# A change to a kernel

A Trainium2 kernel in Tile for eight cores. Each change is traced through the code before it is run; then its result is given, and at the end why.

## The inputs

From the reference program:

~~~python
kernel_name = 'mk_adaln_d1_jaxref_r8_ce9e51'
~~~

The reference program's inputs, by name, type and shape, before any split over the cores:

~~~text
L0_attn_x: bfloat16 [8, 512, 128]
L0_attn_W_in: bfloat16 [256, 128]
L0_attn_W_state: bfloat16 [128, 128]
L0_attn_W_dt: bfloat16 [128, 128]
L0_attn_b_dt: bfloat16 [128]
L0_attn_A_log: bfloat16 [128]
L0_attn_W_C: bfloat16 [128, 128]
L0_attn_D: bfloat16 [128]
L0_attn_W_out: bfloat16 [128, 128]
L0_ffn_Wq: bfloat16 [128, 128]
L0_ffn_bq: bfloat16 [128]
L0_ffn_Wk: bfloat16 [128, 128]
L0_ffn_bk: bfloat16 [128]
L0_ffn_Wv: bfloat16 [128, 128]
L0_ffn_bv: bfloat16 [128]
L0_ffn_Wo: bfloat16 [128, 128]
L0_ffn_bo: bfloat16 [128]
L0_ffn_Wg: bfloat16 [128, 8]
L0_ffn_bg: bfloat16 [8]
L0_ffn_W1: bfloat16 [8, 128, 512]
L0_ffn_b1: bfloat16 [8, 512]
L0_ffn_W2: bfloat16 [8, 512, 128]
L0_ffn_b2: bfloat16 [8, 128]
L0_ffn_g1: bfloat16 [128]
L0_ffn_be1: bfloat16 [128]
L0_ffn_g2: bfloat16 [128]
L0_ffn_be2: bfloat16 [128]
L0_c: bfloat16 [8, 128]
L0_wmod: bfloat16 [128, 768]
~~~

## The kernel

This version passes the check below.

~~~python
import numpy as np
import ml_dtypes
from concourse import mybir
import concourse.bass as bass
from concourse.libnrt import PhysicalAddress, logical_to_physical_core_id
from concourse.replica_groups import get_dma_mask_from_physical
BF = mybir.dt.bfloat16
F32 = mybir.dt.float32
I32 = mybir.dt.int32
AX = mybir.AxisListType
ACT = mybir.ActivationFunctionType
ALU = mybir.AluOpType
PE_, ACT_, DVE_ = mybir.EngineType.PE, mybir.EngineType.Activation, mybir.EngineType.DVE
PSUM = bass.MemoryType.PSUM
def input_shard_spec():
    all8 = ("core_a", "core_b", "hbm")
    return {"L0_attn_x": (all8, None, None), "L0_c": (all8, None)}
def _consts():
    ident = np.eye(128, dtype=np.float32)
    hm = (np.arange(128)[:, None] % 32 // 8 == np.arange(4)[None, :]).astype(np.float32)
    sw = np.eye(128, dtype=np.float32)[np.arange(128) ^ 4]
    h16 = (np.arange(128)[:, None] // 8 == np.arange(16)[None, :]).astype(np.float32)
    last = (np.arange(128) == 127).astype(np.float32)[:, None]
    c1 = np.eye(128, dtype=np.float32)
    c1[127, :] = -1.0
    c1[:, 127] = 0.0
    c = np.arange(512)
    tok = (c // 256) * 256 + 2 * (c % 128) + (c % 256) // 128
    i = np.arange(128) % 8
    inv = (1.0 / 10000.0 ** (np.arange(0, 8, 2, dtype=np.float32) / 8)).astype(np.float32)
    ang = tok[None, :].astype(np.float32) * inv[i % 4][:, None]
    cos = np.cos(ang)
    sin = np.sin(ang) * np.where(i < 4, -1.0, 1.0)[:, None]
    guard = np.concatenate([h16 @ h16.T, np.ones((128, 128)), h16], axis=1)
    return (
        guard.astype(ml_dtypes.bfloat16),
        np.concatenate([ident, hm, 1.0 - last, last, c1, sw], axis=1).astype(ml_dtypes.bfloat16),
        np.stack([cos, sin], axis=1).reshape(128, 1024).astype(ml_dtypes.bfloat16),
    )
def kernel(tc, ins, outs):
    nc = tc.nc
    out = outs[0]
    I = ins
    EPS = 1e-5
    SAFE = 75.0
    SPMAX = float(np.log(np.expm1(10.0)))
    c_guard, c_small, c_rope = _consts()
    d_guard = nc.inline_tensor(c_guard, name="cst_guard")
    d_small = nc.inline_tensor(c_small, name="cst_small")
    d_rope = nc.inline_tensor(c_rope, name="cst_rope")
    with (
        tc.sbuf_pool(name="w", bufs=1) as wp,
        tc.sbuf_pool(name="pp", bufs=14) as pp,
        tc.sbuf_pool(name="hp", bufs=3) as hp,
        tc.psum_pool(name="big", bufs=3) as big,
        tc.psum_pool(name="av", bufs=1) as avp,
        tc.psum_pool(name="ms", bufs=1) as ms,
    ):
        def W(shape, dt, name):
            return wp.tile(shape, dt, name=name)
        def chain(shape, dt, name, h):
            return (avp, ms)[h].tile(shape, dt, name=name, tag=("av", "m")[h])
        x_sb = W([128, 2, 2, 128], BF, "x_sb")
        xv = I["L0_attn_x"][0].rearrange("(h p t) d -> p h t d", h=2, p=128)
        cs = W([128, 390], BF, "cs")
        win = W([128, 2, 128], BF, "win")
        wraw = W([128, 3, 128], BF, "wraw")
        wout = W([128, 128], BF, "wout")
        wmod = W([128, 768], BF, "wmod")
        rows = [W([3, 128], BF, "rowsA"), W([4, 128], BF, "rowsB"), W([4, 128], BF, "rowsC")]
        ccol = W([128, 1], BF, "ccol")
        nc.sync.dma_start(x_sb[:, 0], xv[:, 0])
        nc.scalar.dma_start(ccol[:], I["L0_c"][:, :].rearrange("o d -> d o"))
        nc.scalar.dma_start(cs[:], d_small[:, :])
        nc.scalar.preload_act_table_set("natural_log_exp_and_others")
        nc.sync.dma_start(wmod[:], I["L0_wmod"][:, :])
        nc.sync.dma_start(wraw[:, 1], I["L0_attn_W_dt"][:, :])
        nc.sync.dma_start(win[:, 0], I["L0_attn_W_in"][0:128, :])
        nc.sync.dma_start(wraw[:, 0], I["L0_attn_W_state"][:, :])
        nc.sync.dma_start(win[:, 1], I["L0_attn_W_in"][128:256, :])
        nc.sync.dma_start(x_sb[:, 1], xv[:, 1])
        RN = [
            ["L0_attn_b_dt", "L0_attn_A_log", "L0_attn_D"],
            ["L0_ffn_bq", "L0_ffn_bk", "L0_ffn_bv", "L0_ffn_bo"],
            ["L0_ffn_g1", "L0_ffn_be1", "L0_ffn_g2", "L0_ffn_be2"],
        ]
        for k in (0, 2, 1):
            tile_, names = rows[k], RN[k]
            for r, nme in enumerate(names):
                nc.gpsimd.dma_start(tile_[r : r + 1, :], I[nme][:].unsqueeze(0))
        nc.sync.dma_start(wraw[:, 2], I["L0_attn_W_C"][:, :])
        nc.sync.dma_start(wout[:], I["L0_attn_W_out"][:, :])
        wqk = W([128, 2, 128], BF, "wqk")
        nc.sync.dma_start(wqk[:, 1], I["L0_ffn_Wk"][:, :])
        nc.sync.dma_start(wqk[:, 0], I["L0_ffn_Wq"][:, :])
        rope = W([128, 2, 512], BF, "rope")
        nc.sync.dma_start(rope[:], d_rope[:, :].rearrange("p (a b) -> p a b", a=2))
        wv = W([128, 128], BF, "wv")
        nc.sync.dma_start(wv[:], I["L0_ffn_Wv"][:, :])
        wo = W([128, 128], BF, "wo")
        nc.sync.dma_start(wo[:], I["L0_ffn_Wo"][:, :])
        wg = W([128, 8], BF, "wg")
        nc.sync.dma_start(wg[:], I["L0_ffn_Wg"][:, :])
        b2 = W([128, 128], BF, "b2")
        b1p = W([128, 8, 512], BF, "b1p")
        bgp = W([128, 8], BF, "bgp")
        nc.gpsimd.memset(b2[:], 0.0)
        nc.gpsimd.memset(bgp[:], 0.0)
        w1 = W([128, 8, 512], BF, "w1")
        w2 = W([128, 8, 4, 128], BF, "w2")
        for q in range(2):
            nc.sync.dma_start(w1[:, 4 * q : 4 * q + 4], I["L0_ffn_W1"][4 * q : 4 * q + 4].rearrange("e d f -> d e f"))
        ident = cs[:, 0:128]
        eps_t = W([128, 1], F32, "eps_t")
        nc.vector.memset(eps_t[:], EPS)
        euler = W([128, 2], F32, "euler")
        nc.gpsimd.memset(euler[:], float(np.e))
        mhalf = W([128, 2], F32, "mhalf")
        nc.vector.memset(mhalf[:], -0.5)
        nc.vector.memset(b1p[:, 0:7], 0.0)
        nc.gpsimd.memset(b1p[:, 7], 0.0)
        def ln_mv(src_aps, nm):
            n = len(src_aps)
            st = W([128, n, 6], F32, nm + "_st")
            mv = W([128, n, 2], F32, nm + "_mv")
            for t, s in enumerate(src_aps):
                nc.vector.bn_stats(st[:, t], s)
            for t in range(n):
                nc.vector.bn_aggr(mv[:, t], st[:, t])
            return mv
        def ln_rstd_act(mv, nm):
            n = mv.shape[1]
            r = W([128, n], F32, nm + "_r")
            lv = W([128, n], F32, nm + "_lv")
            nc.scalar.activation(lv[:], mv[:, :, 1], ACT.Ln, bias=eps_t[:])
            nc.scalar.activation(r[:], lv[:], ACT.Exp, scale=-0.5)
            return r
        def ln_rstd_pool(mv, nm):
            n = mv.shape[1]
            r = W([128, n], F32, nm + "_r")
            lv = W([128, n], F32, nm + "_lv")
            nc.vector.tensor_scalar(lv[:], mv[:, :, 1], EPS, None, ALU.add)
            nc.gpsimd.tensor_tensor(r[:], lv[:], mhalf[:, 0:n], ALU.pow)
            return r
        def ln_stats(src_aps, nm, pool_pow):
            mv = ln_mv(src_aps, nm)
            return mv, (ln_rstd_pool if pool_pow else ln_rstd_act)(mv, nm)
        def clampg(dst, src, n, nm):
            a = W([128, n], F32, nm + "_a")
            nc.vector.scalar_tensor_tensor(a[:], src, -1.0, src, ALU.mult, ALU.max)
            s = W([128, n], F32, nm + "_s")
            nc.vector.tensor_scalar(s[:], src, 0.0, 2.0, ALU.is_ge, ALU.mult)
            nc.vector.tensor_scalar(s[:], s[:], -1.0, None, ALU.add)
            nc.vector.scalar_tensor_tensor(dst, a[:], 0.25, s[:], ALU.max, ALU.mult)
        hT = W([128, 4, 128], BF, "hT")
        h2T = W([128, 4, 128], BF, "h2T")
        qT = W([128, 512], BF, "qT")
        kT = W([128, 512], BF, "kT")
        x2 = W([128, 4, 128], F32, "x2")
        hs = W([128, 512], BF, "hs")
        KM = [W([128, 4, 256], BF, f"KM{h}") for h in range(2)]
        vaug = W([128, 4, 16, 9], BF, "vaug")
        xn = W([128, 4, 128], BF, "xn")
        xn2 = W([128, 4, 128], BF, "xn2")
        sc = W([128, 1], BF, "sc")
        ce = W([128, 2], F32, "ce")
        mod = W([128, 6], F32, "mod")
        ca1 = W([128, 1], F32, "ca1")
        cb1 = W([128, 1], F32, "cb1")
        wT = W([128, 4, 128], BF, "wT")
        A = W([128, 2, 128], BF, "A")
        col = W([128, 11], F32, "col")
        c_bdt, c_alog, c_D, _, _, c_bv, c_bo, c_g1, c_be1, c_g2, c_be2 = [col[:, k : k + 1] for k in range(11)]
        colb = W([128, 3], BF, "colb")
        rt = W([128, 4], F32, "rt")
        nrate = W([128, 1], F32, "nrate")
        hmask = W([128, 6], F32, "hmask")
        woT = W([128, 2, 128], BF, "woT")
        ga = W([128, 1], F32, "ga")
        wos = W([128, 128], BF, "wos")
        wqr = W([128, 2, 128], BF, "wqr")
        MM = W([128, 128], BF, "MM")
        w1p = W([128, 8, 512], BF, "w1p")
        bqr = W([128, 2], F32, "bqr")
        V_ = nc.vector
        S_ = nc.scalar
        T_ = nc.tensor
        def bt(shape, dt, name):
            return big.tile(shape, dt, name=name, tag="b")
        def columns(k):
            n = (3, 4, 4)[k]
            c0 = (0, 3, 7)[k]
            colps = bt([128, n], BF, f"colps{k}")
            T_.transpose(colps[:], rows[k][:], ident[0:n, 0:n])
            V_.tensor_copy(col[:, c0 : c0 + n], colps[:])
            return colps
        def apply_ln(dst, src, mv, r, h):
            for t in range(2):
                V_.tensor_scalar(dst[:, 2 * h + t], src[t], mv[:, t, 0:1], r[:, t : t + 1], ALU.subtract, ALU.mult)
        def transpose2(src, name, h):
            tp = chain([128, 2, 128], BF, f"{name}{h}", h)
            for t in range(2):
                T_.transpose(tp[:, t], src[:, 2 * h + t], ident)
            return tp
        class Half:
            def __init__(self, h):
                self.h = h
                self.sl = slice(256 * h, 256 * h + 256)
            def w(self, nm, dt=F32):
                return W([128, 256], dt, f"{nm}{self.h}")
            def stats1(self):
                self.xs = [x_sb[:, self.h, t] for t in range(2)]
                self.mv = ln_mv(self.xs, f"ln1_{self.h}")
            def rstd1_ln(self):
                self.r = W([128, 2], F32, f"ln1_{self.h}_r")
                self.lv = W([128, 2], F32, f"ln1_{self.h}_lv")
                S_.activation(self.lv[:], self.mv[:, :, 1], ACT.Ln, bias=eps_t[:])
            def rstd1_exp(self):
                S_.activation(self.r[:], self.lv[:], ACT.Exp, scale=-0.5)
            def norm1(self):
                apply_ln(xn, self.xs, self.mv, self.r, self.h)
                self.tp = transpose2(xn, "tp", self.h)
            def modulate1(self):
                dst = hT[:, 2 * self.h : 2 * self.h + 2]
                if self.h == 0:
                    V_.tensor_scalar(dst, self.tp[:], ca1[:], mod[:, 0:1], ALU.mult, ALU.add)
                else:
                    S_.activation(dst, self.tp[:], ACT.Identity, bias=mod[:, 0:1], scale=ca1[:])
                self.pz = bt([128, 4, 256], F32, f"pz{self.h}")
            def mm(self, slot, w_):
                T_.matmul(self.pz[:, slot], lhsT=w_, rhs=hT[:, 2 * self.h : 2 * self.h + 2].rearrange("d t p -> d p t"), start=True, stop=True)
            def xd_(self):
                self.xd = self.w("xd")
                V_.tensor_scalar(self.xd[:], self.pz[:, 0], c_bdt, SPMAX, ALU.add, ALU.min)
            def gs_(self):
                self.gs = self.w("gs", BF)
                V_.tensor_scalar(self.gs[:], self.pz[:, 3], -40.0, None, ALU.max)
            def decay(self, between=None):
                xe = self.w("xe")
                S_.activation(xe[:], self.xd[:], ACT.Exp)
                S_.activation(self.xd[:], xe[:], ACT.Ln, bias=1.0)
                if between:
                    between()
                self.dc = self.w("dc")
                S_.activation(self.dc[:], self.xd[:], ACT.Exp, scale=nrate[:])
            def silu_act(self, k):
                if k == 0:
                    self.sx = [self.w("eg"), self.w("lg"), self.w("sg0", BF)]
                    S_.activation(self.sx[0][:], self.gs[:], ACT.Exp, scale=-1.0)
                elif k == 1:
                    S_.activation(self.sx[1][:], self.sx[0][:], ACT.Ln, bias=1.0)
                else:
                    S_.activation(self.sx[2][:], self.sx[1][:], ACT.Exp, scale=-1.0)
            def silu_mul(self):
                self.sg = self.w("sg", BF)
                V_.tensor_tensor(self.sg[:], self.sx[2][:], self.gs[:], ALU.mult)
            def nb_(self):
                self.nb = self.w("nb")
                V_.scalar_tensor_tensor(self.nb[:], self.dc[:], -1.0, self.pz[:, 2], ALU.add, ALU.mult)
            def scan(self):
                V_.tensor_tensor_scan(hs[:, self.sl], self.dc[:], self.nb[:], 0.0 if self.h == 0 else hs[:, 255:256], ALU.mult, ALU.subtract)
            def py_(self):
                self.py = chain([128, 256], F32, f"py{self.h}", self.h)
                T_.matmul(self.py[:], lhsT=wT[:, 3], rhs=hs[:, self.sl], start=True, stop=True)
            def out_z(self):
                self.z = self.w("z", BF)
                V_.tensor_tensor(self.z[:], self.sg[:], self.py[:], ALU.mult)
            def out_po(self):
                z = self.z
                po = chain([128, 2, 128], F32, f"po{self.h}", self.h)
                zv = z[:].rearrange("d (p t) -> d t p", t=2)
                for t in range(2):
                    T_.matmul(po[:, t], lhsT=hT[:, 2 * self.h + t], rhs=woT[:, 1], start=True, stop=False)
                    T_.matmul(po[:, t], lhsT=zv[:, t], rhs=woT[:, 0], start=False, stop=True)
                self.po = po
            def resid(self):
                h = self.h
                V_.tensor_tensor(x2[:, 2 * h : 2 * h + 2], self.po[:], x_sb[:, h], ALU.add)
                self.x2s = [x2[:, 2 * h + t] for t in range(2)]
                self.mv2 = ln_mv(self.x2s, f"ln2_{h}")
            def rstd2(self):
                self.r2 = (ln_rstd_pool if self.h else ln_rstd_act)(self.mv2, f"ln2_{self.h}")
            def norm2(self):
                h = self.h
                apply_ln(xn2, self.x2s, self.mv2, self.r2, h)
                self.tq = transpose2(xn2, "tq", h)
            def modulate2(self):
                h = self.h
                tq = self.tq
                V_.tensor_scalar(h2T[:, 2 * h : 2 * h + 2], tq[:], cb1[:], mod[:, 3:4], ALU.mult, ALU.add)
            def proj(self, j, pq):
                h2f = h2T[:, 2 * self.h : 2 * self.h + 2].rearrange("p a b -> p (a b)")
                for c, w_ in enumerate((wqk[:, j], wqr[:, j])):
                    T_.matmul(pq[c], lhsT=w_, rhs=h2f, start=True, stop=True)
                setattr(self, f"pq{j}", pq)
                setattr(self, f"e{j}", W([128, 2, 256], BF, f"e{self.h}{j}"))
                setattr(self, f"t{j}", W([128, 2, 256], BF, f"t12{self.h}{j}"))
            def pbias(self, j, c):
                return (col[:, 3 + j : 4 + j], bqr[:, j : j + 1])[c]
            def evac(self, j, c):
                S_.activation(getattr(self, f"e{j}")[:, c], getattr(self, f"pq{j}")[c], ACT.Identity, bias=self.pbias(j, c))
            def turn_sb(self, j, c0, c1):
                V_.tensor_tensor(getattr(self, f"t{j}")[:, c0:c1], getattr(self, f"e{j}")[:, c0:c1], rope[:, c0:c1, self.sl], ALU.mult)
            def turn_ps(self, j, c):
                V_.scalar_tensor_tensor(getattr(self, f"t{j}")[:, c], getattr(self, f"pq{j}")[c], self.pbias(j, c), rope[:, c, self.sl], ALU.add, ALU.mult)
            def turn_sum(self, j):
                t12 = getattr(self, f"t{j}")
                V_.tensor_tensor((qT, kT)[j][:, self.sl], t12[:, 0], t12[:, 1], ALU.add)
            def rotate(self, j):
                for c in range(2):
                    self.turn_ps(j, c)
                self.turn_sum(j)
        H0, H1 = Half(0), Half(1)
        cg = W([128, 272], BF, "cg")
        h16 = W([128, 16], F32, "h16")
        nc.gpsimd.memset(vaug[:], 1.0)
        nc.sync.dma_start(b1p[127:128], I["L0_ffn_b1"][:, :].unsqueeze(0))
        nc.sync.dma_start(b2[0:8, :], I["L0_ffn_b2"][:, :])
        nc.sync.dma_start(bgp[127:128, :], I["L0_ffn_bg"][:].unsqueeze(0))
        nc.sync.dma_start(cg[:], d_guard[:, :])
        for q in range(2):
            nc.sync.dma_start(w2[:, 4 * q : 4 * q + 4], I["L0_ffn_W2"][4 * q : 4 * q + 4].rearrange("e (c p) d -> p e c d", p=128))
        def front():
            H0.stats1()
            S_.activation(ce[:, 0:1], ccol[:], ACT.Exp, scale=-1.0)
            H0.rstd1_ln()
            H0.rstd1_exp()
            V_.tensor_scalar(ce[:, 1:2], ce[:, 0:1], 1.0, None, ALU.add)
            V_.reciprocal(ce[:, 1:2], ce[:, 1:2])
            V_.tensor_tensor(sc[:], ccol[:], ce[:, 1:2], ALU.mult)
            modps = bt([128, 6], F32, "modps")
            for j in range(6):
                T_.matmul(modps[:, j : j + 1], lhsT=wmod[:, 128 * j : 128 * j + 128], rhs=sc[:], start=True, stop=True)
            tps1 = bt([128, 128], BF, "tps1")
            T_.transpose(tps1[:], wraw[:, 1], ident)
            S_.copy(wT[:, 1], tps1[:])
            H0.norm1()
            V_.tensor_copy(mod[:], modps[:])
            V_.tensor_scalar(ca1[:], mod[:, 1:2], 1.0, None, ALU.add)
            H0.modulate1()
            gav = W([128, 2], F32, "gav")
            V_.scalar_tensor_tensor(gav[:, 0:1], mod[:, 2:3], -1.0, mod[:, 2:3], ALU.mult, ALU.max)
            V_.tensor_scalar(gav[:, 1:2], mod[:, 2:3], 0.0, 2.0, ALU.is_ge, ALU.mult)
            aps1 = bt([128, 128], F32, "aps1")
            T_.matmul(aps1[:], lhsT=win[:, 0], rhs=wT[:, 1], start=True, stop=True)
            S_.copy(A[:, 1], aps1[:])
            tps0 = bt([128, 128], BF, "tps0")
            T_.transpose(tps0[:], wraw[:, 0], ident)
            S_.copy(wT[:, 0], tps0[:])
            columns(0)
            V_.tensor_scalar(gav[:, 1:2], gav[:, 1:2], -1.0, None, ALU.add)
            V_.scalar_tensor_tensor(rt[:, 0:1], c_alog, -1.0, c_alog, ALU.mult, ALU.max)
            V_.tensor_scalar(rt[:, 2:3], c_alog, 0.0, 1e-4, ALU.max, ALU.add)
            V_.scalar_tensor_tensor(ga[:], gav[:, 0:1], 0.25, gav[:, 1:2], ALU.max, ALU.mult)
            H0.mm(0, A[:, 1])
            aps0 = bt([128, 128], F32, "aps0")
            T_.matmul(aps0[:], lhsT=win[:, 0], rhs=wT[:, 0], start=True, stop=True)
            S_.activation(rt[:, 1:2], rt[:, 0:1], ACT.Exp, scale=-1.0)
            S_.copy(A[:, 0], aps0[:])
            S_.activation(rt[:, 3:4], rt[:, 1:2], ACT.Ln, bias=1.0)
            tpg = bt([128, 128], BF, "tpg")
            T_.transpose(tpg[:], win[:, 1], ident)
            H0.xd_()
            V_.tensor_copy(wT[:, 2], tpg[:])
            V_.scalar_tensor_tensor(nrate[:], rt[:, 2:3], -1.0, rt[:, 3:4], ALU.mult, ALU.subtract)
            H0.mm(2, A[:, 0])
            H1.stats1()
            H0.decay(H1.rstd1_ln)
            H1.rstd1_exp()
            H0.mm(3, wT[:, 2])
            H0.gs_()
            V_.tensor_copy(hmask[:], cs[:, 128:134])
            tpc = bt([128, 128], BF, "tpc")
            T_.transpose(tpc[:], wraw[:, 2], ident)
            columns(2)
            V_.tensor_scalar(MM[:], cs[:, 134:262], c_g1, None, ALU.mult)
            V_.tensor_copy(wT[:, 3], tpc[:])
            V_.tensor_copy(MM[:, 127:128], c_be1)
            H0.nb_()
            V_.tensor_scalar(wos[:], wout[:], ga[:], None, ALU.mult)
            H0.scan()
            for k in range(3):
                H0.silu_act(k)
            d4 = wqr[:].rearrange("p a (h two f) -> p (a h) two f", two=2, f=4)
            s4 = wqk[:].rearrange("p a (h two f) -> p (a h) two f", two=2, f=4)
            nc.gpsimd.tensor_copy(d4[:, :, 0], s4[:, :, 1])
            nc.gpsimd.tensor_copy(d4[:, :, 1], s4[:, :, 0])
            wops = bt([128, 128], BF, "wops")
            T_.transpose(wops[:], wos[:], ident)
            S_.copy(woT[:, 0], wops[:])
            S_.activation(woT[:, 1], wops[:], ACT.Copy, scale=c_D)
            H0.py_()
            H0.silu_mul()
            H1.norm1()
            H1.modulate1()
            H0.out_z()
            colpsB = columns(1)
            V_.tensor_copy(colb[:], colpsB[:, 0:3])
            H0.out_po()
            V_.tensor_scalar(cb1[:], mod[:, 4:5], 1.0, None, ALU.add)
            H0.resid()
            H1.mm(0, A[:, 1])
            H1.mm(2, A[:, 0])
            H1.mm(3, wT[:, 2])
            bqps = chain([128, 2], F32, "bqps", 1)
            T_.matmul(bqps[:], lhsT=cs[:, 262:390], rhs=colb[:, 0:2], start=True, stop=True)
            wps = [bt([128, 512], F32, "wps"), chain([128, 512], F32, "wps", 1)]
            for e in range(2):
                T_.matmul(wps[e][:], lhsT=MM[:], rhs=w1[:, e], start=True, stop=True)
            H0.rstd2()
            V_.tensor_copy(bqr[:], bqps[:])
            H1.xd_()
            H0.norm2()
            H1.gs_()
            H1.decay()
            H0.modulate2()
            H0.proj(1, [bt([128, 256], F32, f"pk0{c}")[:] for c in range(2)])
            H0.proj(0, [chain([128, 256], F32, f"pq0{c}", c)[:] for c in range(2)])
            H1.nb_()
            V_.tensor_tensor(w1p[:, 0], wps[0][:], b1p[:, 0], ALU.add)
            S_.copy(w1p[:, 1], wps[1][:])
            nc.gpsimd.tensor_tensor(w1p[96:128, 1], w1p[96:128, 1], b1p[96:128, 1], ALU.add)
            H0.evac(1, 0)
            H0.evac(1, 1)
            H0.evac(0, 1)
            H0.turn_ps(0, 0)
            H0.turn_sb(1, 0, 2)
            H0.turn_sb(0, 1, 2)
            H0.turn_sum(1)
            H0.turn_sum(0)
            mask(0, 0)
            for k in range(3):
                H1.silu_act(k)
            H1.scan()
        def front_v(h):
            pv = chain([128, 2, 128], F32, f"pv{h}", 0)
            for t in range(2):
                nc.tensor.matmul(pv[:, t], lhsT=h2T[:, 2 * h + t], rhs=wv[:], start=True, stop=True)
            nc.vector.tensor_copy(vaug[:, 2 * h : 2 * h + 2, :, 0:8], pv[:].rearrange("p t (h d) -> p t h d", d=8))
        SCL = float(1.0 / np.sqrt(8.0))
        def mask(kh, hd):
            nc.vector.tensor_scalar(KM[kh][:, hd], kT[:, 256 * kh : 256 * kh + 256], hmask[:, hd : hd + 1], None, ALU.mult)
        def heads(i):
            return [4 * (2 * (i % 2) + a) + i // 2 for a in range(2)]
        def scores(qh, kh, j, between=None):
            S = [big.tile([128, 4, 256], F32, name="s", tag="b") for _ in range(2)]
            for k2 in range(2):
                for g in range(4):
                    r = slice(32 * g, 32 * g + 32)
                    nc.tensor.matmul(S[g // 2][:, 2 * (g % 2) + k2], lhsT=KM[kh][r, j, 128 * k2 : 128 * k2 + 128], rhs=qT[r, 256 * qh : 256 * qh + 256], start=True, stop=True)
            for b in range(2):
                P[(qh, kh, 2 * j + b)] = expo(S[b])
                if between and b == 0:
                    between()
        def expo(s):
            p = pp.tile([128, 4, 256], BF, name="p", tag="p")
            nc.scalar.activation(p[:], s[:], ACT.Exp, scale=SCL)
            return p
        P = {}
        av = [avp.tile([128, 2, 16, 9], F32, name=f"av{i}", tag="av") for i in range(2)]
        def avmm(qh, i, P):
            for a in range(2):
                for t in range(2):
                    for kt in range(4):
                        nc.tensor.matmul(
                            av[qh][:, t, heads(i)[a]],
                            lhsT=P[kt // 2][:, 2 * a + kt % 2, 128 * t : 128 * t + 128],
                            rhs=vaug[:, kt, heads(i)[a]],
                            start=(kt == 0),
                            stop=(kt == 3),
                        )
        x1T = W([128, 4, 128], BF, "x1T")
        acc = W([128, 4, 128], F32, "acc")
        comb = W([128, 4, 8], F32, "comb")
        ao = W([128, 4, 128], BF, "ao")
        aoT = W([128, 4, 128], BF, "aoT")
        x1n = W([128, 4, 128], BF, "x1n")
        bo2 = W([128, 1], F32, "bo2")
        h2b = W([128, 4, 128], BF, "h2b")
        MT = W([128, 128], BF, "MT")
        wgp = W([128, 8], BF, "wgp")
        G2 = W([128, 128], F32, "G2")
        B2 = W([128, 128], F32, "B2")
        pps = None
        def prep_post():
            nonlocal pps
            pps = chain([128, 137], F32, "pps", 0)
            nc.tensor.matmul(pps[:, 0:128], lhsT=MM[:], rhs=ident, start=True, stop=True)
            nc.tensor.matmul(pps[:, 128:136], lhsT=MM[:], rhs=wg[:], start=True, stop=True)
            nc.tensor.matmul(pps[:, 136:137], lhsT=wo[:], rhs=colb[:, 2:3], start=True, stop=True)
        def prep_post_evac():
            nc.vector.tensor_copy(MT[:], pps[:, 0:128])
            nc.vector.tensor_tensor(wgp[:], pps[:, 128:136], bgp[:], ALU.add)
            nc.vector.tensor_scalar(bo2[:], pps[:, 136:137], c_bo, None, ALU.add)
        def bias_residual(h):
            for t in (2 * h, 2 * h + 1):
                nc.gpsimd.tensor_scalar(h2b[:, t], h2T[:, t], bo2[:], None, ALU.add)
        def prep_w1(*es):
            wps = [chain([128, 512], F32, "wps", k) for k in range(len(es))]
            for w_, e in zip(wps, es):
                nc.tensor.matmul(w_[:], lhsT=MM[:], rhs=w1[:, e], start=True, stop=True)
            for w_, e in zip(wps, es):
                nc.vector.tensor_tensor(w1p[:, e], w_[:], b1p[:, e], ALU.add)
        def prep_w1_in(e, h):
            wps = chain([128, 512], F32, "wps", h)
            nc.tensor.matmul(wps[:], lhsT=MM[:], rhs=w1[:, e], start=True, stop=True)
            nc.vector.tensor_tensor(w1p[:, e], wps[:], b1p[:, e], ALU.add)
        def prep_w1_act(e):
            wps = bt([128, 512], F32, "wps")
            nc.tensor.matmul(wps[:], lhsT=MM[:], rhs=w1[:, e], start=True, stop=True)
            S_.copy(w1p[:, e], wps[:])
            nc.gpsimd.tensor_tensor(w1p[96:128, e], w1p[96:128, e], b1p[96:128, e], ALU.add)
        gbr = W([128, 3, 128], F32, "gbr")
        def tail_rows():
            scb = W([128, 128], BF, "scb")
            nc.gpsimd.tensor_copy(scb[:], sc[:].to_broadcast([128, 128]))
            g2b = W([128, 2, 128], BF, "g2b")
            nc.gpsimd.tensor_copy(g2b[:, 0], c_g2.to_broadcast([128, 128]))
            nc.gpsimd.tensor_copy(g2b[:, 1], c_be2.to_broadcast([128, 128]))
            gbp = avp.tile([128, 3, 128], F32, name="gbp", tag="av")
            nc.tensor.matmul(gbp[:, 0], lhsT=scb[:], rhs=wmod[:, 640:768], start=True, stop=True)
            nc.tensor.matmul(gbp[:, 1], lhsT=g2b[:, 0], rhs=ident, start=True, stop=True)
            nc.tensor.matmul(gbp[:, 2], lhsT=g2b[:, 1], rhs=ident, start=True, stop=True)
            return gbp
        def tail_scale():
            gbc = W([128, 128], F32, "gbc")
            clampg(gbc[:], gbr[:, 0], 128, "gb")
            nc.gpsimd.tensor_tensor(G2[:], gbc[:], gbr[:, 1], ALU.mult)
            nc.gpsimd.tensor_tensor(B2[:], gbc[:], gbr[:, 2], ALU.mult)
            for t in range(4):
                nc.gpsimd.tensor_tensor(x2[:, t], x2[:, t], B2[:], ALU.add)
        cbbs = [W([128, 2, 128], BF, f"cbb{i}") for i in range(2)]
        for c_ in cbbs:
            nc.gpsimd.memset(c_[:], 0.0)
        nsafe = W([1, 1], I32, "nsafe")
        use_tm = W([128, 256], mybir.dt.uint16, "use_tm")
        nc.gpsimd.memset(use_tm[:], 0)
        ao_tm = W([128, 4, 128], BF, "ao_tm")
        nc.gpsimd.memset(ao_tm[:], 0.0)
        sq = W([128, 2, 512], BF, "sq")
        def square(j, h):
            src = (kT, qT)[j][:, 256 * h : 256 * h + 256]
            nc.gpsimd.tensor_tensor(sq[:, j, 256 * h : 256 * h + 256], src, src, ALU.mult)
        def guard():
            nc.gpsimd.tensor_copy(h16[:], cg[:, 256:272])
            nmax = W([128, 2], F32, "nmax")
            for j in range(2):
                nps = ms.tile([128, 512], F32, name=f"nps{j}", tag="m")
                nc.tensor.matmul(nps[:], lhsT=cg[:, 0:128], rhs=sq[:, j], start=True, stop=True)
                nc.vector.reduce_max(nmax[:, j : j + 1], nps[:], axis=AX.X)
                yield
            safe = W([128, 1], F32, "safe")
            nc.vector.tensor_tensor(safe[:], nmax[:, 0:1], nmax[:, 1:2], ALU.mult)
            safeb = W([128, 1], BF, "safeb")
            nc.vector.tensor_scalar(safeb[:], safe[:], 8.0 * SAFE * SAFE, None, ALU.is_le)
            yield
            cps = ms.tile([128, 1], F32, name="cps", tag="m")
            nc.tensor.matmul(cps[:], lhsT=cg[:, 128:256], rhs=safeb[:], start=True, stop=True)
            nc.vector.tensor_copy(nsafe[:], cps[0:1, :])
            yield
            yield nc.values_load(nsafe[0:1, 0:1], min_val=0, max_val=128, skip_runtime_bounds_check_because="a count of the 128 partitions")
        def attention_true_max():
            nc.vector.memset(use_tm[:], 1)
            with tc.For_i(0, 16) as hd:
                kh = W([128, 512], BF, "kh")
                nc.vector.tensor_scalar(kh[:], kT[:], h16[:, bass.ds(hd, 1)], None, ALU.mult)
                vh = W([128, 4, 8], BF, "vh")
                nc.vector.tensor_copy(vh[:], vaug[:, :, bass.ds(hd, 1), 0:8].rearrange("p a o d -> p a (o d)"))
                for qt in range(4):
                    sps = ms.tile([128, 512], F32, name=f"sps{qt}", tag="m")
                    nc.tensor.matmul(sps[:], lhsT=qT[:, 128 * qt : 128 * qt + 128], rhs=kh[:], start=True, stop=True)
                    mx = W([128, 3], F32, f"mx{qt}")
                    nc.vector.reduce_max(mx[:, 0:1], sps[:], axis=AX.X)
                    nc.vector.tensor_scalar(mx[:, 1:2], mx[:, 0:1], -SCL, None, ALU.mult)
                    pr = W([128, 4, 128], BF, f"pr{qt}")
                    nc.scalar.activation(pr[:].rearrange("p a b -> p (a b)"), sps[:], ACT.Exp, scale=SCL, bias=mx[:, 1:2], accum_out=mx[:, 2:3])
                    ptp = ms.tile([128, 4, 128], BF, name=f"ptp{qt}", tag="m")
                    for kt in range(4):
                        nc.tensor.transpose(ptp[:, kt], pr[:, kt], ident)
                    prT = W([128, 4, 128], BF, f"prT{qt}")
                    nc.vector.tensor_copy(prT[:], ptp[:])
                    ops = ms.tile([128, 8], F32, name=f"ops{qt}", tag="m")
                    for kt in range(4):
                        nc.tensor.matmul(ops[:], lhsT=prT[:, kt], rhs=vh[:, kt], start=(kt == 0), stop=(kt == 3))
                    nc.vector.reciprocal(mx[:, 0:1], mx[:, 2:3])
                    nc.vector.tensor_scalar(ao_tm[:, qt].rearrange("p (h d) -> p h d", d=8)[:, bass.ds(hd, 1)].rearrange("p o d -> p (o d)"), ops[:], mx[:, 0:1], None, ALU.mult)
        def normalise(i, between=None):
            t0 = 2 * i
            rec = W([128, 2, 16], F32, f"rec{i}")
            nc.vector.reciprocal(rec[:], av[i][:, :, :, 8])
            if between is not None:
                between()
            nc.vector.tensor_tensor(
                ao[:, t0 : t0 + 2].rearrange("p t (h d) -> p t h d", d=8),
                av[i][:, :, :, 0:8],
                rec[:].unsqueeze(3).to_broadcast([128, 2, 16, 8]),
                ALU.mult,
            )
            nc.vector.copy_predicated(
                ao[:, t0 : t0 + 2].rearrange("p t d -> p (t d)"),
                use_tm[:],
                ao_tm[:, t0 : t0 + 2].rearrange("p t d -> p (t d)"),
            )
        def top2_weights(ls, m8):
            d = W([128, 2], F32, "top_d")
            nc.vector.tensor_tensor(d[:], m8[:, :, 1], m8[:, :, 0], ALU.subtract)
            z = W([128, 2], F32, "top_z")
            nc.gpsimd.tensor_tensor(z[:], euler[:], d[:], ALU.pow)
            first = W([128, 2, 8], F32, "top_first")
            nc.vector.tensor_tensor(first[:], ls[:], m8[:, :, 0:1].to_broadcast([128, 2, 8]), ALU.is_ge)
            mk = W([128, 2, 8], F32, "mk0")
            nc.vector.tensor_tensor(mk[:], ls[:], m8[:, :, 1:2].to_broadcast([128, 2, 8]), ALU.is_ge)
            yield
            yield
            w = W([128, 2, 3], F32, "top_w")
            nc.vector.tensor_scalar(z[:], z[:], 1.0, None, ALU.add)
            nc.vector.reciprocal(w[:, :, 0], z[:])
            nc.vector.tensor_scalar(w[:, :, 1], w[:, :, 0], -1.0, 1.0, ALU.mult, ALU.add)
            nc.vector.tensor_scalar(w[:, :, 2], w[:, :, 0], 2.0, -1.0, ALU.mult, ALU.add)
            nc.vector.tensor_tensor(first[:], first[:], w[:, :, 2:3].to_broadcast([128, 2, 8]), ALU.mult)
            nc.vector.tensor_tensor(first[:], first[:], w[:, :, 1:2].to_broadcast([128, 2, 8]), ALU.add)
            nc.vector.tensor_tensor(comb[:, 0:2], mk[:], first[:], ALU.mult)
        def top2_tanh(ls, m8):
            msum = W([128, 2], F32, "msum1")
            nc.vector.tensor_tensor(msum[:], m8[:, :, 0], m8[:, :, 1], ALU.add)
            mk = W([128, 2, 8], F32, "mk1")
            nc.vector.tensor_tensor(mk[:], ls[:], m8[:, :, 1:2].to_broadcast([128, 2, 8]), ALU.is_ge)
            zz = W([128, 2, 8], F32, "zz1")
            nc.vector.scalar_tensor_tensor(zz[:], ls[:], 2.0, msum[:].unsqueeze(2).to_broadcast([128, 2, 8]), ALU.mult, ALU.subtract)
            yield
            z2 = W([128, 2, 8], F32, "z21")
            nc.scalar.activation(z2[:], zz[:], ACT.Tanh, scale=0.5)
            yield
            nc.vector.tensor_scalar(zz[:], z2[:], 0.5, 0.5, ALU.mult, ALU.add)
            nc.vector.tensor_tensor(comb[:, 2:4], mk[:], zz[:], ALU.mult)
        def post(i):
            t0 = 2 * i
            def pt(shape, dt, name):
                return big.tile(shape, dt, name=name, tag="b") if i else ms.tile(shape, dt, name=name, tag="m")
            tpa = pt([128, 2, 128], BF, name=f"tpa{i}")
            for t in range(2):
                nc.tensor.transpose(tpa[:, t], ao[:, t0 + t], ident)
            nc.vector.tensor_copy(aoT[:, t0 : t0 + 2], tpa[:])
            yield
            ps = pt([128, 2, 128], F32, name=f"ps{i}")
            for t in range(2):
                nc.tensor.matmul(ps[:, t], lhsT=h2b[:, t0 + t], rhs=ident, start=True, stop=False)
                nc.tensor.matmul(ps[:, t], lhsT=aoT[:, t0 + t], rhs=wo[:], start=False, stop=True)
            mv, r = ln_stats([ps[:, t] for t in range(2)], f"ln3_{i}", True)
            yield
            for t in range(2):
                nc.vector.tensor_scalar(x1n[:, t0 + t], ps[:, t], mv[:, t, 0:1], r[:, t : t + 1], ALU.subtract, ALU.mult)
            yield
            tpb = pt([128, 2, 128], BF, name=f"tpb{i}")
            for t in range(2):
                nc.tensor.transpose(tpb[:, t], x1n[:, t0 + t], ident)
            nc.vector.tensor_scalar(x1T[:, t0 : t0 + 2], tpb[:], hmask[:, 4:5], hmask[:, 5:6], ALU.mult, ALU.add)
            yield
            lg = pt([128, 2, 8], F32, name=f"lg{i}")
            for t in range(2):
                nc.tensor.matmul(lg[:, t], lhsT=x1T[:, t0 + t], rhs=wgp[:], start=True, stop=True)
            ls = W([128, 2, 8], F32, f"ls{i}")
            nc.vector.tensor_copy(ls[:], lg[:])
            m8 = W([128, 2, 8], F32, f"m8{i}")
            for t in range(2):
                nc.vector.max(m8[:, t], ls[:, t])
            if i == 0:
                yield from top2_weights(ls, m8)
            else:
                yield from top2_tanh(ls, m8)
            cbb = cbbs[i]
            nc.vector.tensor_copy(cbb[:, :, 0:8], comb[:, t0 : t0 + 2])
            yield
            ctp = pt([128, 2, 128], BF, name=f"ctp{i}")
            for t in range(2):
                nc.tensor.transpose(ctp[:, t], cbb[:, t], ident)
            cT = W([128, 2, 128], BF, f"cT{i}")
            nc.vector.tensor_copy(cT[:], ctp[:])
            yield
            pa = pt([128, 2, 128], F32, name=f"pa{i}")
            for t in range(2):
                nc.tensor.matmul(pa[:, t], lhsT=x1T[:, t0 + t], rhs=MT[:], start=True, stop=False)
                nc.tensor.matmul(pa[:, t], lhsT=cT[:, t], rhs=b2[:], start=False, stop=True)
            if i == 0:
                nc.vector.tensor_copy(acc[:, t0 : t0 + 2], pa[:])
            else:
                nc.vector.tensor_tensor(acc[:, t0 : t0 + 2], acc[:, t0 : t0 + 2], pa[:], ALU.add)
        def moe_up(i, e):
            u = big.tile([128, 4, 256], F32, name="u", tag="b")
            xf = x1T[:, 2 * i : 2 * i + 2].rearrange("p a b -> p (a b)")
            for c in range(4):
                nc.tensor.matmul(u[:, c], lhsT=w1p[:, e, 128 * c : 128 * c + 128], rhs=xf, start=True, stop=True)
            if (i, e) == V[-1]:
                U_last.append(u)
                return last_expert(15)
            hh = hp.tile([128, 4, 256], BF, name="hh", tag="hh")
            nc.scalar.activation(hh[:], u[:], ACT.Gelu)
            return hh
        def down_tiles(m, home):
            i, e = V[m]
            hh = HH.pop(m)
            y = [chain([128, 128], F32, f"yt{m}", home), bt([128, 128], F32, f"yt{m}b")]
            for t in range(2):
                for c in range(4):
                    nc.tensor.matmul(y[t][:], lhsT=hh[:, c, 128 * t : 128 * t + 128], rhs=w2[:, e, c], start=(c == 0), stop=(c == 3))
            for t in range(2):
                tt = 2 * i + t
                nc.vector.scalar_tensor_tensor(acc[:, tt], y[t][:], comb[:, tt, e : e + 1], acc[:, tt], ALU.mult, ALU.add)
        def moe_down(i, e, hh):
            down_acc(i, e, down_mm(i, e, hh))
        def down_mm(i, e, hh):
            y = chain([128, 2, 128], F32, "y", e % 2)
            for t in range(2):
                for c in range(4):
                    nc.tensor.matmul(y[:, t], lhsT=hh[:, c, 128 * t : 128 * t + 128], rhs=w2[:, e, c], start=(c == 0), stop=(c == 3))
            return y
        def down_acc(i, e, y):
            for t in range(2):
                tt = 2 * i + t
                if (i, e) == (1, 0):
                    nc.vector.tensor_scalar(acc[:, tt], y[:, t], comb[:, tt, e : e + 1], None, ALU.mult)
                    continue
                nc.vector.scalar_tensor_tensor(acc[:, tt], y[:, t], comb[:, tt, e : e + 1], acc[:, tt], ALU.mult, ALU.add)
        mine = [W([128, 2, 128], BF, f"mine{i}") for i in range(2)]
        every = W([128, 8, 256], BF, "every")
        GROUPS = ((1,), (2, 3), (4, 5), (6, 7))
        group = [W([128, len(ranks), 256], BF, f"group{g}") for g, ranks in enumerate(GROUPS)]
        fin = W([128, 4, 128], F32, "fin")
        def final(i):
            t0 = 2 * i
            mv, r = ln_stats([acc[:, t0 + t] for t in range(2)], f"ln4_{i}", True)
            yield
            for t in range(2):
                nc.vector.scalar_tensor_tensor(fin[:, t0 + t], acc[:, t0 + t], mv[:, t, 0:1], G2[:], ALU.subtract, ALU.mult)
            yield
            for t in range(2):
                nc.vector.scalar_tensor_tensor(mine[i][:, t], fin[:, t0 + t], r[:, t : t + 1], x2[:, t0 + t], ALU.mult, ALU.add)
        def last_expert(m):
            i, e = V[m]
            u = U_last[0]
            hh = hp.tile([128, 4, 256], BF, name="hh", tag="hh")
            for t in range(2):
                nc.scalar.activation(hh[:, :, 128 * t : 128 * t + 128], u[:, :, 128 * t : 128 * t + 128], ACT.Gelu)
            S_.preload_act_table_set("natural_log_exp_and_others")
            return hh
        def last_down():
            down_tiles(15, 1)
            mv = ln_mv([acc[:, 2 + t] for t in range(2)], "ln4_1")
            r = W([128, 2], F32, "ln4_1_r")
            lv = W([128, 2], F32, "ln4_1_lv")
            for t in range(2):
                S_.activation(lv[:, t : t + 1], mv[:, t, 1:2], ACT.Ln, bias=eps_t[:])
            for t in range(2):
                S_.activation(r[:, t : t + 1], lv[:, t : t + 1], ACT.Exp, scale=-0.5)
            for t in range(2):
                nc.vector.scalar_tensor_tensor(fin[:, 2 + t], acc[:, 2 + t], mv[:, t, 0:1], G2[:], ALU.subtract, ALU.mult)
            for t in range(2):
                nc.vector.scalar_tensor_tensor(mine[1][:, t], fin[:, 2 + t], r[:, t : t + 1], x2[:, 2 + t], ALU.mult, ALU.add)
        U = [(0, 0, j) for j in range(4)] + [(0, 1, j) for j in range(4)] + [(1, kh, j) for j in range(4) for kh in range(2)]
        V = [(i, e) for i in range(2) for e in range(8)]
        HH = {}
        U_last = []
        g_post = [post(0), post(1)]
        g_guard = guard()
        def step(g):
            return next(g, None)
        def av_of(p, b):
            qh, kh, j = U[p]
            if kh == 1:
                i = 2 * j + b
                avmm(qh, i, (P[(qh, 0, i)], P[(qh, 1, i)]))
        def slow_path(n_safe):
            with tc.If(n_safe < 128):
                attention_true_max()
        at = {p: [] for p in range(-1, 40)}
        def k1():
            pk = chain([128, 2, 256], F32, "pk1", 1)
            H1.proj(1, [pk[:, c] for c in range(2)])
        def q1():
            pq = chain([128, 2, 256], F32, "pq1", 1)
            H1.proj(0, [pq[:, c] for c in range(2)])
        gbp = []
        at[0] += [
            lambda: mask(0, 1),
            H1.py_,
            lambda: gbp.append(tail_rows()),
            H1.silu_mul,
            H1.out_z,
            lambda: nc.vector.tensor_copy(gbr[:], gbp[0][:]),
            H1.out_po,
            lambda: square(0, 0),
            lambda: square(1, 0),
        ]
        at[1] += [H1.resid, H1.rstd2, lambda: mask(0, 2), lambda: front_v(0), lambda: mask(0, 3)]
        at[2] += [prep_post, H1.norm2, prep_post_evac, H1.modulate2]
        at[3] += [k1, lambda: H1.rotate(1), lambda: mask(1, 0), lambda: front_v(1), lambda: prep_w1_act(7), lambda: mask(1, 1), q1]
        at[4] += [
            lambda: H1.rotate(0),
            lambda: square(0, 1),
            lambda: square(1, 1),
            lambda: prep_w1(2),
            lambda: mask(1, 2),
            lambda: mask(1, 3),
        ]
        at[6] += [tail_scale, lambda: bias_residual(0), lambda: bias_residual(1)]
        for p in (5, 6, 6, 7):
            at[p].insert(0, lambda: step(g_guard))
        at[8] = [lambda: slow_path(step(g_guard)), lambda: normalise(0)] + at[8]
        def p0():
            step(g_post[0])
        at[9] += [lambda: prep_w1(3, 4)]
        at[10] += [p0]
        at[11] += [lambda: prep_w1_in(5, 1)]
        at[12] += [p0]
        at[13] += [p0]
        pre = {14: p0}
        at[14] += [p0]
        mid = {15: p0}
        at[15] += [lambda: prep_w1_in(6, 1), p0]
        def attention(lo, hi):
            for p in range(lo, hi):
                qh, kh, j = U[p]
                scores(qh, kh, j, mid.get(p))
                if p in pre:
                    pre[p]()
                if p > 0:
                    av_of(p - 1, 0)
                    av_of(p - 1, 1)
                for fn in at[p]:
                    fn()
        def up(m):
            if m < 16:
                HH[m] = moe_up(*V[m])
        def moe():
            tc.keep_in_program_order(nc.scalar.preload_act_table_set("gelu_and_others"))
            up(0)
            av_of(15, 0)
            up(1)
            av_of(15, 1)
            normalise(1, lambda: step(g_post[0]))
            up(2)
            step(g_post[0])
            for m in range(15):
                if m in (4, 8):
                    y = down_mm(*V[m], HH.pop(m))
                    step(g_post[1])
                    down_acc(*V[m], y)
                elif m >= 13:
                    down_tiles(m, m % 2)
                else:
                    moe_down(*V[m], HH.pop(m))
                if m == 6:
                    step(g_post[1])
                if m in (7, 9, 10):
                    step(g_final)
                if m == 10:
                    exchange_first()
                up(m + 3)
                if m in (0, 1, 2, 5, 10, 11):
                    step(g_post[1])
            last_down()
            store(0)
            to_root()
        g_final = final(0)
        for g in range(4):
            nc.gpsimd.memset(group[g][:], 0.0)
        with tc.collective(replica_groups=[list(range(8))], shared_outs=[every[:], *(g_[:] for g_ in group)], sems=5) as cc:
            def exchange_first():
                cc.remote_dma_broadcast_einops(every[:], mine[0][:].rearrange("p a b -> p (a b)"), remote_sem=cc.sems[0], repeat="R p f -> S p R f")
            def to_root():
                for arm in tc.SwitchCoreId([mybir.EngineType.Pool], n=128):
                    r = arm.logical % 8
                    phys = [logical_to_physical_core_id(arm.logical - r + k, arm.node_id_4) for k in range(8)]
                    masks = [get_dma_mask_from_physical(p, phys[0]) for p in phys]
                    root = PhysicalAddress.from_phys(phys[0])
                    for g, ranks in enumerate(GROUPS):
                        for t in range(2 if r in ranks else 0):
                            cc.remote_dma(
                                group[g][:, ranks.index(r), 128 * t : 128 * t + 128],
                                mine[1][:, t],
                                remote_sem=cc.sems[1 + g],
                                pid=root.pnc,
                                routing_id=root.rid,
                                dma_engine_mask=masks[r],
                            )
                        if r == 0:
                            cc.wait_inc(cc.sems[1 + g], sum(2 * masks[k].bit_count() for k in ranks), acquire=[group[g][:]])
            def store(i):
                ov = out[:, 256 * i : 256 * i + 256].rearrange("r (p t) d -> p r (t d)", t=2)
                if i == 0:
                    cc.wait_inc(cc.sems[0], 16, acquire=[every[:]])
                    for q in range(2):
                        nc.sync.dma_start(ov[:, 4 * q : 4 * q + 4], every[:, 4 * q : 4 * q + 4])
                else:
                    nc.scalar.dma_start(ov[:, 0], mine[1][:].rearrange("p a b -> p (a b)"))
                    for g, eng in ((0, nc.sync), (1, nc.scalar), (2, nc.sync), (3, nc.sync)):
                        ranks = GROUPS[g]
                        eng.dma_start(ov[:, ranks[0] : ranks[-1] + 1], group[g][:])
            with tc.manual_schedule(engines={PE_, ACT_, DVE_, mybir.EngineType.Pool}):
                front()
                attention(0, 16)
                moe()
            store(1)
~~~

## The check

Each version is built for the chip and then run in the instruction-level simulator with its race detector on. The run must end, and the outputs must be finite and agree with the reference within bounds. A version can fail by a data race, a semaphore race, a deadlock, NaN or inf, wrong values, a read of memory that it has not written, or a refusal by the build. The simulator fills memory that was never written with NaN and refuses most reads of bytes that still belong to an earlier tile. Tile gives a tile its slot at its first write; tiles of one tag take their slots in the order in which the code first writes them, while other ready work may be reordered; a deadlock over slots is found when the kernel is built.

## Change 1, to the kernel above

~~~diff
--- before.py
+++ after.py
@@ -505,11 +505,6 @@
             wps = chain([128, 512], F32, "wps", h)
             nc.tensor.matmul(wps[:], lhsT=MM[:], rhs=w1[:, e], start=True, stop=True)
             nc.vector.tensor_tensor(w1p[:, e], wps[:], b1p[:, e], ALU.add)
-        def prep_w1_act(e):
-            wps = bt([128, 512], F32, "wps")
-            nc.tensor.matmul(wps[:], lhsT=MM[:], rhs=w1[:, e], start=True, stop=True)
-            S_.copy(w1p[:, e], wps[:])
-            nc.gpsimd.tensor_tensor(w1p[96:128, e], w1p[96:128, e], b1p[96:128, e], ALU.add)
         gbr = W([128, 3, 128], F32, "gbr")
         def tail_rows():
             scb = W([128, 128], BF, "scb")
@@ -793,7 +788,7 @@
         ]
         at[1] += [H1.resid, H1.rstd2, lambda: mask(0, 2), lambda: front_v(0), lambda: mask(0, 3)]
         at[2] += [prep_post, H1.norm2, prep_post_evac, H1.modulate2]
-        at[3] += [k1, lambda: H1.rotate(1), lambda: mask(1, 0), lambda: front_v(1), lambda: prep_w1_act(7), lambda: mask(1, 1), q1]
+        at[3] += [k1, lambda: H1.rotate(1), lambda: mask(1, 0), lambda: front_v(1), lambda: mask(1, 1), q1]
         at[4] += [
             lambda: H1.rotate(0),
             lambda: square(0, 1),
@@ -809,6 +804,7 @@
         def p0():
             step(g_post[0])
         at[9] += [lambda: prep_w1(3, 4)]
+        at[7] += [lambda: prep_w1_in(7, 1)]
         at[10] += [p0]
         at[11] += [lambda: prep_w1_in(5, 1)]
         at[12] += [p0]
~~~

### Trace

1. The diff, in order:
   - Hunk 1 deletes `prep_w1_act`: a `big` tile of tag "b", one PE matmul, a ScalarE copy to `w1p[:, e]`, and a Pool add on partitions 96–127.
   - Hunk 2 drops `prep_w1_act(7)` from `at[3]`.
   - Hunk 3 appends `prep_w1_in(7, 1)` to `at[7]`: tile `wps` [128, 512] F32 in pool `ms`, tag "m", one matmul, and a VectorE add into `w1p[:, 7]`.

2. Is any use of the deleted name left? `front()` writes its own copy for expert 1 inline, without calling the helper. The only call was in `at[3]`, and hunk 2 removes it.

3. Is `w1p` still complete? Experts 0 and 1 are written in `front`, 2 by `prep_w1(2)` in `at[4]`, 3 and 4 in `at[9]`, 5 in `at[11]`, 6 in `at[15]`, 7 now in `at[7]`. The first reader of expert 7 is `moe_up(0, 7)`, reached by `up(m + 3)` at m = 4, inside `moe()`, after all sixteen attention units. The second reader is `moe_up(1, 7)`, at m = 12. Both follow the write, and the tracked dependence orders PE behind DVE.

4. Does `at[7]` really keep the new entry? The list starts empty. `for p in (5, 6, 6, 7): at[p].insert(0, ...)` puts a guard step in it, then `at[7] += [lambda: prep_w1_in(7, 1)]` appends. Only `at[8]` is rebuilt by assignment, and that happened earlier. The order at p = 7 is therefore guard step four, then the new preparation.

5. Who holds the single "m" slot then? At p = 3, `q1` writes `pq1`, read by `H1.rotate(0)` in `at[4]`. The guard then runs: p = 5 writes `nps0` and reduces it; p = 6 writes `nps1`, reduces it, and forms `safeb`; p = 7 writes `cps`, and `nc.vector.tensor_copy(nsafe[:], cps[0:1, :])` reads it. That copy is the last access of `cps`, and it precedes the new DVE add in the code. The new matmul waits for the copy, and the copy waits only for the `cps` matmul, which is earlier on PE. No cycle results.

6. Who needs "m" next? `slow_path` in `at[8]` writes `sps0` inside the `If`, or `tpa0` follows in `at[10]`. The new tile's only reader, the DVE add, is issued before the `If`, so its release does not sit inside or behind that block. The fifth guard step only loads `nsafe`, which is complete.

7. Could the other single slot, `av`, be hit? From p = 5 to `normalise(0)` in `at[8]` it belongs to `av[0]`; a request there would wait on later code. The index is `chain(..., h)` with h = 1, and `(avp, ms)[1]` is `ms`. `av[0]` is untouched.

8. Does tag "b" suffer from one tile fewer? After the p = 3 scores, both S tiles are read by `expo`. At p = 4, two more S tiles are written. Three slots with no helper tile between leave only completed exponentials to wait for. The `P` tiles, 14 slots of tag "p", keep their order.

9. Does the wider bias add read unwritten bytes? The deleted Pool add touched only `b1p[96:128, 7]`; the new one reads all of `b1p[:, 7]`. `nc.gpsimd.memset(b1p[:, 7], 0.0)` fills all partitions, and the DMA fills row 127 for all eight experts. The values agree: rows 0–126 gain zero, row 127 gains `b1`. The F32 sum is rounded once, rather than twice.

10. Are the operands legal? 512 F32 columns make 2048 bytes, exactly one bank, as the Trainium skill's PSUM page requires of one matmul. The VectorE add has one PSUM input, one SBUF input and a bf16 SBUF output; that page allows at most one PSUM tensor input. `MM` and `w1[:, 7]` were written in `front` and by the second `w1` DMA.

11. What waits go with the removed block? The ScalarE copy and the Pool add fed only `w1p[:, 7]`. Pool's next program work, the `square` calls in `at[4]`, reads `qT` and `kT`, which DVE writes. Nothing relied on the removed pair.

12. Weighing: the riskiest new access is the `wps` matmul into the one "m" slot between `cps` and the conditional. The line `nc.vector.tensor_copy(nsafe[:], cps[0:1, :])`, issued earlier on DVE, frees that slot, and the add in `prep_w1_in` frees it again before `at[8]`. No fault was found; the forecast is a pass.

Verdict before the run: it passes the check (chance of passing: 95 in 100).

### Result

The version passed the check.

## Why change 1 passed

A near version deadlocked:

~~~text
concourse.bass_interp.DeadlockException: Deadlock detected!
Tile wps_1081 (needed by I-1082, InstMatmult from kernel.py::506) is waiting for a slot of tag 'av' of pool 'av' (bufs=1); all of that tag's slots are held by av1_213.
If the tiles on a line above must be live at the same time, raise bufs= for their tag or give some of them another tag.
Core 0, ins I-1083, InstTensorTensor from kernel.py::507 deadlocked waiting for instruction I-1082, InstMatmult from kernel.py::506 to complete in instruction I-1083
Core 0, ins I-1086, InstMatmult from kernel.py::450 deadlocked waiting for instruction I-1082, InstMatmult from kernel.py::506 to start in instruction I-1086
[cut]
~~~

From that version to this one:

~~~diff
--- before.py
+++ after.py
@@ -805,7 +805,8 @@
             step(g_post[0])
         at[9] += [lambda: prep_w1(3, 4)]
+        at[7] += [lambda: prep_w1_in(7, 1)]
         at[10] += [p0]
         at[11] += [lambda: prep_w1_in(5, 1)]
-        at[12] += [p0, lambda: prep_w1_in(7, 0)]
+        at[12] += [p0]
         at[13] += [p0]
         pre = {14: p0}
~~~

The place most at risk is the PSUM slot that `prep_w1_in(7, 1)` takes, since `av` and `ms` each have `bufs=1`. With `h` = 1, `chain` picks `(avp, ms)[1]`, tag "m". At p = 7 the guard step, inserted ahead of the appended call, writes `cps` and then reads it with `nc.vector.tensor_copy(nsafe[:], cps[0:1, :])`. That read frees the slot. The new VectorE add reads `wps` and frees it again before `at[8]`.

The near version asked for tag "av" instead, through `prep_w1_in(7, 0)` in `at[12]`. `U[9]` is (1, 1, 0), so `av_of(p - 1, 0)` first writes `av[1]` at p = 10, and `normalise(1, ...)` reads it only in `moe()`, after further `avmm` calls.

The message matches: the tile `wps_1081` waits for tag 'av', "held by av1_213". I-1083, likely the add of `prep_w1_in`, waits for I-1082 to complete; the later matmul I-1086 waits for I-1082 to start. The release of `av[1]` lies behind the matmul that needs its slot. The rule comes from the code and the message: with one slot per tag, the old tile's last reader must not wait for the new tile's first write or for work queued behind it.

On a chip. No chip run of this version is shown, and a pass in the simulator leaves that open.

The trace in hindsight. The forecast was right. Steps 5 and 7 decided it: `cps` is read before the new matmul, and index 1 selects `ms`, so `av[0]` stays untouched.

Step 6 is false in "or `tpa0` follows in `at[10]`": `prep_w1(3, 4)` in `at[9]` takes tag "m" first, for expert 4. Its matmul meets a slot already released by the new add and, after it, by the tiles inside the `If` of `at[8]`, so the finding stands.

The pass settles the doubt over the slot before the conditional for the simulator.

To carry over. When a preparation moves between attention units and takes a single-slot PSUM tag, list that tag's tiles around the new place and check that the previous one's last reader does not wait for the new first write or for work queued behind it.
